# A change to a kernel

A Trainium2 kernel in raw Bass. Each change is traced through the code before it is run; then its result is given, and at the end why.

## The inputs

From the reference program:

~~~python
kernel_name = 'mk_sandwich_d2_jaxref_r8_48b1c0'
~~~

The reference program's inputs, by name, type and shape:

~~~text
L0_attn_x: float32 [2, 1024, 128]
L0_attn_mem: float32 [64, 128]
L0_attn_wq: float32 [128, 128]
L0_attn_wk: float32 [128, 128]
L0_attn_wv: float32 [128, 128]
L0_attn_wo: float32 [128, 128]
L0_attn_w1: float32 [512, 128]
L0_attn_b1: float32 [512]
L0_attn_w2: float32 [128, 512]
L0_attn_b2: float32 [128]
L0_attn_lin1: float32 [128, 128]
L0_attn_lin2: float32 [128, 128]
L0_attn_alpha: float32 []
L0_attn_theta: float32 []
L0_ffn_router_w: float32 [8, 128]
L0_ffn_Wg: float32 [8, 352, 128]
L0_ffn_Wu: float32 [8, 352, 128]
L0_ffn_Wd: float32 [8, 128, 352]
L1_attn_Wd_q_w: float32 [128, 64]
L1_attn_Wd_q_b: float32 [64]
L1_attn_Wu_q_w: float32 [64, 128]
L1_attn_Wu_q_b: float32 [128]
L1_attn_Wq_r_w: float32 [64, 128]
L1_attn_Wq_r_b: float32 [128]
L1_attn_Wk_r_w: float32 [128, 128]
L1_attn_Wk_r_b: float32 [128]
L1_attn_Wd_kv_w: float32 [128, 64]
L1_attn_Wd_kv_b: float32 [64]
L1_attn_Wu_k_w: float32 [64, 128]
L1_attn_Wu_k_b: float32 [128]
L1_attn_Wu_v_w: float32 [64, 128]
L1_attn_Wu_v_b: float32 [128]
L1_attn_Wo_w: float32 [128, 128]
L1_attn_Wo_b: float32 [128]
L1_ffn_W_r: float32 [128, 128]
L1_ffn_W_k: float32 [128, 128]
L1_ffn_W_v: float32 [128, 128]
L1_ffn_mu_r: float32 [128]
L1_ffn_mu_k: float32 [128]
~~~

## The kernel

This version passes the check below. Parts that the changes do not touch are left out, as marked.

~~~python
from contextlib import ExitStack
import numpy as np
import concourse.bass as bass
from concourse import mybir
F32 = mybir.dt.float32
BF16 = mybir.dt.bfloat16
U32 = mybir.dt.uint32
ALU = mybir.AluOpType
ACT = mybir.ActivationFunctionType
AX = mybir.AxisListType
P = 128
B, S, D = 2, 1024, 128
# ... lines 13 to 17 left out
TT = TOK // P
# ... lines 19 to 23 left out
E, TOPK, I = 8, 2, 352
IC = [(0, 128), (128, 128), (256, 96)]
NH1, DH1 = 16, 8
DC = 64
NB = 512
# ... lines 29 to 38 left out
def offsets(pack):
    at, out = 0, {}
# ... lines 41 to 51 left out
def build(nc, packA, packB, packC, x_in, mem, out):
# ... lines 53 to 56 left out
    with ctx:
# ... lines 58 to 69 left out
        ident = w("ident")
        idb = sb("idb", [P, P], BF16)
        X = sb("X", [P, TT, D])
        Y = sb("Y", [P, TT, D])
        epsc = sb("epsc", [P, 1])
        ps = ctx.enter_context(nc.psum_tensor("ps", [P, 8, NB], F32))
# ... lines 76 to 88 left out
def norm_statistics(dve, chain, src, tiles, stats, mv):
    for t in range(tiles):
        last = chain.add(dve.bn_stats(stats[:, t, :], src[:, t, :]))
# ... lines 92 to 95 left out
def residual_norm(nc, sem, ident, ps, X, Y, XNT, epsc, tag, out=None):
    with ExitStack() as c:
# ... lines 98 to 105 left out
        xn_ready, turned, stored = sem(tag + "xn_ready"), sem(tag + "turned"), sem(tag + "stored")
# ... lines 107 to 159 left out
def first_layer(nc, sem, w, ident, idb, ps, X, Y, epsc, WA, WB, packA, packB, x_in, mem,
                loaded_a, loaded_b, loaded_x):
    SCALE = 1.0 / float(np.sqrt(DH0).astype(np.float32))
    with ExitStack() as c0:
# ... lines 164 to 170 left out
        with ExitStack() as c:
# ... lines 172 to 189 left out
            xn_ready, turned, xt_ready = sem("l0_xn_ready"), sem("l0_turned"), sem("l0_xt_ready")
# ... lines 191 to 195 left out
            with nc.Block() as block:
# ... lines 197 to 252 left out
                def _(act):
# ... lines 254 to 262 left out
                    for j in range(5):
# ... lines 264 to 269 left out
                        for h in (0, 1):
                            act.activation(KM[:, h, NB * j:NB * j + n], ps[:, 4 + j % 2, 0:n], ACT.Copy,
                                           scale=w("headmask")[:, h:h + 1]).then_inc(k_out, 1)
# ... lines 273 to 322 left out
            with nc.Block() as block:
                @block.tensor
                def _(pe):
                    pe.wait_ge(cast, 4)
                    for s in range(T0 + 2):
# ... lines 328 to 369 left out
                        if t < T0:
# ... lines 371 to 380 left out
                            for h in range(NH0):
                                hs = slice(DH0 * h, DH0 * (h + 1))
                                ins = pe.matmul(ps[hs, OB, 0:P], V[0:WIN, t + 1, hs], PTB[:, h, :], start=False, stop=True,
                                                tile_position=(0, DH0 * h))
# ... lines 385 to 393 left out
                def _(act):
                    for s in range(T0 + 1):
# ... lines 396 to 410 left out
                        if 0 <= g < T0:
# ... lines 412 to 414 left out
                            act.activation(hT[:, :, :], ps[:, HB, :].rearrange("p (k n) -> p k n", k=HC), ACT.Copy,
                                           scale=0.5).then_inc(q["ht_out"], 1)
# ... lines 417 to 422 left out
                        if 0 <= g < T0:
# ... lines 424 to 426 left out
                            act.activation(errT[:, :], ps[:, EB, P:2 * P], ACT.Copy).then_inc(q["errt_ready"], 1)
                        if t < T0:
# ... lines 429 to 431 left out
                            act.activation(Osb[:, :], ps[:, OB, 0:P], ACT.Copy).then_inc(q["osb_ready"], 1)
                @block.vector
                def _(dve):
                    dve.wait_ge(x_in_ready, 16)
                    for s in range(T0 + 1):
                        t, g = s, s - 1
                        if t < T0:
                            dve.wait_ge(q["s_ready"], t + 1)
# ... lines 440 to 442 left out
                            for k in range(2):
                                dve.tensor_reduce(nmax[:, t % 2, 2 * k:2 * k + 2], ps[:, SB[k], 0:2 * KW].rearrange("p (h k) -> p h k", h=2),
                                                  AX.X, ALU.max, negate=True).then_inc(q["nmax_ready"], 1)
                            dve.wait_ge(q["nmax_ready"], 2 * (t + 1))
                            dve.tensor_scalar(nbias[:, :], nmax[:, t % 2, :], SCALE, None, ALU.mult).then_inc(q["nbias_ready"], 1)
                        if 0 <= g < T0:
# ... lines 449 to 452 left out
                            dve.scalar_tensor_tensor(out=H2[:, :], in0=Th[:, :], scalar=1.0, in1=ps[:, ZB, :],
                                                     op0=ALU.add, op1=ALU.mult).then_inc(q["h_ready"], 1)
                            dve.wait_ge(q["h_ready"], g + 1)
                            dve.scalar_tensor_tensor(out=U[:, :], in0=Th[:, :], scalar=1.0, in1=H2[:, :],
                                                     op0=ALU.subtract, op1=ALU.mult).then_inc(q["u_done"], 1)
                        if t < T0:
                            dve.wait_ge(q["p_ready"], NH0 * (t + 1))
                            dve.reciprocal(rinv[:, :], rowsum[:, :]).then_inc(q["sum_e"], 1)
# ... lines 461 to 463 left out
                            dve.tensor_copy(rwide[:, :, :], rinv[:, :].unsqueeze(2).to_broadcast([P, NH0, DH0])).then_inc(q["rwide_ready"], 1)
                            dve.wait_ge(q["pt_ready"], NH0 * (t + 1))
                            dve.tensor_copy(PTA[:, :, :], ps[:, SB[0], :].rearrange("p (k n) -> p k n", k=NH0)).then_inc(q["pta_out"], 1)
                        if 0 <= g < T0:
# ... lines 468 to 475 left out
                            dve.scalar_tensor_tensor(out=W2[:, :], in0=Th[:, :], scalar=2.0, in1=U[:, :],
                                                     op0=ALU.mult, op1=ALU.subtract).then_inc(q["w_done"], 1)
                        if t < T0:
                            dve.wait_ge(q["osb_ready"], t + 1)
                            dve.tensor_tensor(OT[:, P * t:P * (t + 1)], Osb[:, :], ps[:, OB, P:2 * P], ALU.mult).then_inc(q["ot_ready"], 1)
                        if 0 <= g < T0:
# ... lines 482 to 486 left out
                            dve.scalar_tensor_tensor(out=dz[:, :], in0=W2[:, :], scalar=2.0, in1=ps[:, ZB, :],
                                                     op0=ALU.add, op1=ALU.mult).then_inc(q["dz_ready"], 1)
# ... lines 489 to 497 left out
        updated_mlp(nc, sem, w, ident, ps, XT, OT, dzsum, errsum, G1, G2, Y, loaded_b)
def updated_mlp(nc, sem, w, ident, ps, XT, OT, dzsum, errsum, G1, G2, Y, loaded_b):
    with ExitStack() as c:
# ... lines 501 to 515 left out
        g_psum, tanh_ready, mg_ready, turned, y_ready = (sem("um_g_psum"), sem("um_tanh_ready"), sem("um_mg_ready"),
# ... lines 517 to 520 left out
        with nc.Block() as block:
            @block.vector
            def _(dve):
# ... lines 524 to 534 left out
                dve.scalar_tensor_tensor(out=w1n[:, :], in0=G1, scalar=nth[:, 2:3], in1=w1k[:, :],
                                         op0=ALU.mult, op1=ALU.add).then_inc(new_ready, 1)
                dve.wait_ge(bsum_ready, 1)
                dve.scalar_tensor_tensor(out=b1n[:, :], in0=ps[:, 0, 0:HC], scalar=nth[:, 2:3], in1=b1k[:, :],
                                         op0=ALU.mult, op1=ALU.add).then_inc(new_ready, 1)
                dve.scalar_tensor_tensor(out=b2n[:, :], in0=ps[:, 0, HC:HC + 1], scalar=nth[:, 0:1], in1=b2k[:, :],
                                         op0=ALU.mult, op1=ALU.add).then_inc(new_ready, 1)
                dve.wait_ge(g2t_ready, 1)
                dve.scalar_tensor_tensor(out=w2n[:, :], in0=ps[:, 1, :], scalar=nth[:, 1:2], in1=w2k[:, :],
                                         op0=ALU.mult, op1=ALU.add).then_inc(new_ready, 1)
                for j in range(NJ):
# ... lines 546 to 552 left out
                    dve.scalar_tensor_tensor(out=a1[:, :], in0=t1[:, :], scalar=1.0, in1=swaT[:, :],
                                             op0=ALU.add, op1=ALU.mult).then_inc(a_done, 1)
                    dve.wait_ge(tanh_ready, 2 * j + 2)
                    dve.wait_ge(mem_ready, j + 1)
                    dve.scalar_tensor_tensor(out=a2[:, :], in0=t2[:, :], scalar=1.0, in1=memT[:, :],
                                             op0=ALU.add, op1=ALU.mult).then_inc(a_done, 1)
                    dve.wait_ge(a_done, 2 * j + 2)
                    if j:
                        dve.wait_ge(turned, j)
                    dve.tensor_tensor(mg[:, :], a1[:, :], a2[:, :], ALU.add).then_inc(mg_ready, 1)
            @block.tensor
            def _(pe):
# ... lines 565 to 582 left out
                for j in range(NJ):
                    if j:
                        pe.wait_ge(swa_ready, j)
                    pe.matmul(ps[:, 5, :], w("woT"), OT[:, cols[j]:cols[j] + NB], start=True, stop=True).then_inc(swa_psum, 1)
# ... lines 587 to 601 left out
                    ins.then_inc(turned, 1)
# ... lines 603 to 605 left out
            def _(act):
                act.wait_ge(new_ready, 4)
                for j in range(NJ):
# ... lines 609 to 619 left out
                    act.activation(t1[:, :], ps[:, 6, :], ACT.Tanh, scale=0.5).then_inc(tanh_ready, 1)
                    act.wait_ge(g_psum, 2 * j + 2)
                    act.activation(t2[:, :], ps[:, 7, :], ACT.Tanh, scale=0.5).then_inc(tanh_ready, 1)
                    act.wait_ge(turned, j + 1)
                    act.activation(Y[:, 4 * j:4 * j + 4, :], ps[:, 0, :].rearrange("p (t d) -> p t d", d=D), ACT.Copy,
                                   scale=0.5).then_inc(y_ready, 1)
                act.wait_ge(y_ready, NJ)
def wait(eng, sem, value):
    if isinstance(value, int) and value <= 0:
        return
    eng.wait_ge(sem, value)
def experts(nc, sem, w, ident, ps, XNT, Y, loaded_b, WC, packC, loaded_c):
    with ExitStack() as c:
# ... lines 633 to 639 left out
        with nc.Block() as block:
# ... lines 641 to 650 left out
            def _(act):
                act.wait_ge(d_ready, 1)
                act.activation(ee[:, :, :], dd[:, :, :], ACT.Exp).then_inc(e_ready, 1)
# ... lines 654 to 682 left out
        gu_ready, silu_ready, h_ready, turned, ht_out, down_done, y_out, staged, padded = (
            sem("ex_" + n) for n in "gu_ready silu_ready h_ready turned ht_out down_done y_out staged padded".split())
# ... lines 685 to 688 left out
        with nc.Block() as block:
            @block.tensor
            def _(pe):
# ... lines 692 to 709 left out
                def body(i, first, last):
                    for u in range(U):
# ... lines 712 to 719 left out
                        ins.then_inc(turned, 1)
# ... lines 721 to 727 left out
            def _(act):
# ... lines 729 to 732 left out
                def out_of_psum(i, u):
                    wait(act, turned, U * i + u + 1)
                    wait(act, down_done, U * i + u - 1)
                    act.activation(hT[:, u % 2, :, :], ps[:, TB + u % 2, 0:3 * P].rearrange("p (k n) -> p k n", k=3),
                                   ACT.Copy).then_inc(ht_out, 1)
                def body(i, first):
                    for u in range(U):
                        silu(i, u)
                        if not (first and u == 0):
# ... lines 742 to 747 left out
            def _(dve):
                dve.wait_ge(padded, 1)
                def tile_out(i, k):
                    wait(dve, down_done, U * i + E * (k + 1))
                    dve.tensor_copy(Y[:, bass.ds(2 * i + k, 1), :], ps[:, YB + k % 2, 0:D].unsqueeze(1)).then_inc(y_out, 1)
                def body(i, first):
                    for u in range(U):
                        wait(dve, silu_ready, U * i + u + 1)
                        wait(dve, turned, U * i + u - 1)
                        wait(dve, staged, 2 * (2 * i + u // E + 1))
                        dve.scalar_tensor_tensor(out=h[:, u % 2, 0:I], in0=ps[:, UB + u % 2, 0:I],
                                                 scalar=cs[:, u // E, u % E:u % E + 1], in1=sg[:, u % 2, :],
                                                 op0=ALU.mult, op1=ALU.mult).then_inc(h_ready, 1)
                        if u == 2 and not first:
# ... lines 762 to 770 left out
            def _(pool):
                pool.memset(h[:, :, I:3 * P], 0.0).then_inc(padded, 1)
                def body(i):
                    for k in range(2):
                        wait(pool, gu_ready, E * (2 * i + k - 1))
                        pool.tensor_copy(xs[:, k, :], XNT[:, bass.ds(P * (2 * i + k), P)]).then_inc(staged, 1)
                        wait(pool, h_ready, E * (2 * i + k - 1))
                        pool.tensor_copy(cs[:, k, :].unsqueeze(1), COMB[:, bass.ds(2 * i + k, 1), :]).then_inc(staged, 1)
# ... lines 779 to 781 left out
def second_attention(nc, sem, w, ident, idb, ps, XNT, Y, loaded_c):
    NG = B * NH1 // 4
    KC = S // P
    SCALE = 1.0 / float(np.sqrt(np.float32(NH1 + DC + DC)))
    NR, MR = 9 * DH1, 96
    KR = MR + 3
    NQ = 3
    with ExitStack() as c0:
        def sb(name, shape, dt=F32):
            return c0.enter_context(nc.sbuf_tensor("sa_" + name, shape, dt))
        VA = sb("VA", [P, NG, KC, 4, DH1 + 1])
        ATT = sb("ATT", [P, B, KC, 4, 4 * DH1])
        parts_q = nc.dram_tensor("parts_q", [NG, 3, 4 * DH1, S], BF16, kind="Internal").ap()
        parts_k = nc.dram_tensor("parts_k", [NG, 3, 4 * DH1, S], BF16, kind="Internal").ap()
        QS, KS = sb("QS", [P, NQ, 4, S], BF16), sb("KS", [P, NQ, 4, S], BF16)
        rows_set, parts_out, att_ready = sem("sa_rows_set"), sem("sa_parts_out"), sem("sa_att_ready")
        with ExitStack() as c:
            def sbi(name, shape, dt=F32):
                return c.enter_context(nc.sbuf_tensor("sp_" + name, shape, dt))
            CT = sbi("CT", [P, NB])
            r1, r2, r3, qk = (sbi(n, [P, NB]) for n in ("r1", "r2", "r3", "qk"))
            rest = sbi("rest", [P, NB])
            SPL = sbi("SPL", [P, 2, 3, NB], BF16)
            ct_psum, ct_ready, q_psum, k_psum, v_psum, q_read, k_read, v_read, dve_done, split = (
                sem("sp_" + n) for n in "ct_psum ct_ready q_psum k_psum v_psum q_read k_read v_read dve_done split".split())
            NJ = TOK // NB
            with nc.Block() as block:
                @block.gpsimd
                def _(pool):
                    pool.memset(VA[:, :, :, :, DH1:DH1 + 1], 1.0).then_inc(rows_set, 1)
                    k = 0
                    for n in range(NQ):
                        for dst, a, b, value in ((QS, 64, MR, 0.0), (KS, 64, MR, 0.0), (KS, MR, KR, 1.0)):
# ... lines 815 to 818 left out
                def _(pe):
                    pe.wait_ge(loaded_c, 16)
                    for j in range(NJ):
                        x = XNT[:, NB * j:NB * (j + 1)]
# ... lines 823 to 844 left out
                def _(dve):
# ... lines 846 to 849 left out
                    for j in range(NJ):
                        pos = slice(NB * (j % 2), NB * (j % 2 + 1))
                        cos, sin = w("cos")[:, pos], w("sin")[:, pos]
                        for k, (bank, psum, read, bs) in enumerate((((1, 2, 3), q_psum, q_read, ("b_uq", "b_qr", "b_qr_sw")),
                                                                    ((4, 5, 6), k_psum, k_read, ("b_uk", "b_kr", "b_kr_sw")))):
                            dve.wait_ge(psum, j + 1)
                            chain.add(dve.scalar_tensor_tensor(out=r1[:, :], in0=ps[:, bank[1], :], scalar=w(bs[1]), in1=cos,
                                                               op0=ALU.add, op1=ALU.mult))
                            then(dve.scalar_tensor_tensor(out=r2[:, :], in0=ps[:, bank[2], :], scalar=w(bs[2]), in1=sin,
                                                          op0=ALU.add, op1=ALU.mult))
                            ins = dve.scalar_tensor_tensor(out=r3[:, :], in0=ps[:, bank[0], :], scalar=w(bs[0]), in1=r1[:, :],
                                                           op0=ALU.add, op1=ALU.add)
                            ins.then_inc(read, 1)
                            dve.wait_ge(read, j + 1)
                            then(dve.tensor_tensor(qk[:, :], r3[:, :], r2[:, :], ALU.add))
                            wait(dve, parts_out, 16 * 8 * j)
                            then(dve.tensor_copy(SPL[:, k, 0, :], qk[:, :]))
                            then(dve.tensor_tensor(rest[:, :], qk[:, :], SPL[:, k, 0, :], ALU.subtract))
                            then(dve.tensor_copy(SPL[:, k, 1, :], rest[:, :]))
                            dve.tensor_tensor(SPL[:, k, 2, :], rest[:, :], SPL[:, k, 1, :], ALU.subtract).then_inc(split, 1)
                            dve.wait_ge(split, 2 * j + k + 1)
                        dve.wait_ge(v_psum, j + 1)
                        b, kc = j // 2, 4 * (j % 2)
                        for n in range(4):
                            ins = dve.tensor_tensor(VA[:, 4 * b:4 * b + 4, kc + n, :, 0:DH1],
                                                    ps[:, 7, P * n:P * (n + 1)].rearrange("p (g h d) -> p g h d", h=4, d=DH1),
                                                    w("b_uv_row").rearrange("p (g h d) -> p g h d", h=4, d=DH1), ALU.add)
                            if n < 3:
                                chain.add(ins)
                        ins.then_inc(v_read, 1)
                    dve.wait_ge(v_read, NJ)
                @block.sync
                def _(sp):
                    for j in range(NJ):
                        b, pos = j // 2, slice(NB * (j % 2), NB * (j % 2 + 1))
                        for k, parts in enumerate((parts_q, parts_k)):
                            sp.wait_ge(split, 2 * j + k + 1)
                            for g in range(4):
                                sp.dma_start(parts[4 * b + g, :, :, pos].rearrange("i f n -> f i n"),
                                             SPL[4 * DH1 * g:4 * DH1 * (g + 1), k, :, :]).then_inc(parts_out, 16)
                    sp.wait_ge(parts_out, 16 * 8 * NJ)
        VG = sb("VG", [P, KC, 4, 32])
        PR = sb("PR", [P, 2, 4, S])
        OU = sb("OU", [P, S])
        MX = sb("MX", [P, 4, KC, 2])
        NM, R1, R2 = sb("NM", [P, KC]), sb("R1", [P, KC]), sb("R2", [P, KC])
        MS = sb("MS", [P, 2, KC, KR], BF16)
        RD = sb("RD", [P, KC, 4])
# ... lines 898 to 927 stand in the diff
                sp.wait_ge(rows_set, 1 + 3 * NQ)
                def stack(g):
                    wait(sp, stacked, 16 * NSTACK * g)
                    if not (isinstance(g, int) and g < NQ):
                        sp.wait_ge(st_ready, item_count(g - NQ, IT - 1))
                    for i in range(3):
                        for j in range(3):
                            r = DH1 * (3 * i + j)
                            for dst, parts, k in ((QS, parts_q, i), (KS, parts_k, j)):
                                src = parts[g, k, :, :] if isinstance(g, int) else parts[bass.ds(g, 1), k, :, :].rearrange("o f n -> (o f) n")
                                sp.dma_start(dst[r:r + DH1, bass.ds(g % NQ, 1), :, :].rearrange("d o h n -> d (o h) n"),
                                             src.rearrange("(h d) n -> d h n", d=DH1)).then_inc(stacked, 16)
                for g in range(NQ):
                    stack(g)
                with sp.Fori(NQ, NG) as g:
                    stack(g)
            @block.gpsimd
            def _(pool):
                pool.memset(VG[:, :, :, :], 0.0).then_inc(zeroed, 1)
                pool.memset(MS[:, :, :, :], 0.0).then_inc(zeroed, 1)
                pool.wait_ge(zeroed, 2)
                def values(g):
                    wait(pool, pv_done, KC * g)
                    pool.tensor_copy(VG[:, :, :, 0:DH1 + 1],
                                     VA[:, bass.ds(g, 1), :, :, :].rearrange("p o k h d -> p (o k) h d")).then_inc(vg_ready, 1)
                values(0)
                with pool.Fori(1, NG) as g:
                    values(g)
            @block.tensor
            def _(pe):
                pe.wait_ge(zeroed, 2)
                def row_scores(g, x):
# ... lines 960 to 1077 stand in the diff
                    dve.wait_ge(small_done, base + 1)
                    dve.tensor_copy(MS[:, par, :, MR:MR + 1], NM[:, :].unsqueeze(2)).then_inc(small_done, 1)
                    dve.wait_ge(small_done, base + 2)
                    dve.tensor_tensor(R1[:, :].unsqueeze(2), NM[:, :].unsqueeze(2), MS[:, par, :, MR:MR + 1], ALU.subtract).then_inc(small_done, 1)
                    dve.wait_ge(small_done, base + 3)
                    dve.tensor_copy(MS[:, par, :, MR + 1:MR + 2], R1[:, :].unsqueeze(2)).then_inc(small_done, 1)
# ... lines 1084 to 1106 stand in the diff
                body(0, True, False)
# ... lines 1108 to 1115 stand in the diff
            @block.tensor
            def _(pe):
                for j in range(TT // 4):
                    wait(pe, t_out, j - 1)
                    for n in range(4):
                        b, qt = (4 * j + n) // KC, (4 * j + n) % KC
                        ins = pe.transpose(ps[:, j % 2, P * n:P * (n + 1)], ATT[:, b, qt, :, :].rearrange("p g f -> p (g f)"), ident)
                    ins.then_inc(t_ready, 1)
                    pe.wait_ge(t_out, j + 1)
                    wait(pe, y_ready, j - 1)
                    for n in range(4):
                        ins = pe.matmul(ps[:, 2 + j % 2, P * n:P * (n + 1)], attT[:, j % 2, n, :], w("WoL1"), start=True, stop=True)
                    ins.then_inc(o_ready, 1)
            @block.scalar
            def _(act):
                for j in range(TT // 4):
                    act.wait_ge(t_ready, j + 1)
                    wait(act, o_ready, j - 1)
                    act.activation(attT[:, j % 2, :, :], ps[:, j % 2, :].rearrange("p (t d) -> p t d", d=P), ACT.Copy).then_inc(t_out, 1)
            @block.vector
            def _(dve):
                for j in range(TT // 4):
                    dve.wait_ge(o_ready, j + 1)
                    dve.tensor_tensor(Y[:, 4 * j:4 * j + 4, :], ps[:, 2 + j % 2, :].rearrange("p (t d) -> p t d", d=D),
                                      w("b_o_row").unsqueeze(1).to_broadcast([P, 4, D]), ALU.add).then_inc(y_ready, 1)
                dve.wait_ge(y_ready, TT // 4)
def channel_mix(nc, sem, w, ident, ps, XNT, Y):
    NJ = TOK // NB
    with ExitStack() as c:
        def sb(name, shape, dt=F32):
            return c.enter_context(nc.sbuf_tensor("cm_" + name, shape, dt))
        om = sb("om", [P, 2])
        pr, pk = sb("pr", [P, TOK]), sb("pk", [P, TOK])
        xr, xk = sb("xr", [P, TOK]), sb("xk", [P, TOK])
        r, kr, ka, o = sb("r", [P, 2, NB]), sb("kr", [P, 2, NB]), sb("ka", [P, 2, NB]), sb("o", [P, 2, NB])
        one_minus, shifted, zero, mixed = sem("cm_one_minus"), sem("cm_shifted"), sem("cm_zero"), sem("cm_mixed")
        rk_ready, r_out, k_out, ka_ready, v_ready, o_ready, turned, y_ready = (
            sem("cm_" + n) for n in "rk_ready r_out k_out ka_ready v_ready o_ready turned y_ready".split())
        with nc.Block() as block:
            @block.vector
            def _(dve):
                dve.tensor_scalar(om[:, 0:1], w("mu_r"), -1.0, 1.0, ALU.mult, ALU.add).then_inc(one_minus, 1)
                dve.tensor_scalar(om[:, 1:2], w("mu_k"), -1.0, 1.0, ALU.mult, ALU.add).then_inc(one_minus, 1)
                dve.wait_ge(one_minus, 2)
                dve.wait_ge(zero, 4)
                for b in range(B):
                    for n, dst in enumerate((pr, pk)):
                        dve.tensor_scalar(dst[:, S * b + 1:S * (b + 1)], XNT[:, S * b:S * (b + 1) - 1], om[:, n:n + 1], None,
                                          ALU.mult).then_inc(shifted, 1)
                for b in range(B):
                    for h in range(2):
                        a = S * b + NB * h
                        dve.wait_ge(shifted, 2 * (b + 1))
                        for mu, p, x in (("mu_r", pr, xr), ("mu_k", pk, xk)):
                            dve.scalar_tensor_tensor(out=x[:, a:a + NB], in0=XNT[:, a:a + NB], scalar=w(mu), in1=p[:, a:a + NB],
                                                     op0=ALU.mult, op1=ALU.add).then_inc(mixed, 1)
                for j in range(NJ):
                    dve.wait_ge(k_out, j + 1)
                    wait(dve, v_ready, j - 1)
                    dve.tensor_tensor(ka[:, j % 2, :], kr[:, j % 2, :], kr[:, j % 2, :], ALU.mult).then_inc(ka_ready, 1)
                    dve.wait_ge(v_ready, j + 1)
                    dve.wait_ge(r_out, j + 1)
                    wait(dve, turned, j - 1)
                    dve.tensor_tensor(o[:, j % 2, :], r[:, j % 2, :], ps[:, 4 + j % 2, :], ALU.mult).then_inc(o_ready, 1)
            @block.gpsimd
            def _(pool):
                for b in range(B):
                    for dst in (pr, pk):
                        pool.memset(dst[:, S * b:S * b + 1], 0.0).then_inc(zero, 1)
            @block.tensor
            def _(pe):
                def rk(j):
# ... lines 1188 to 1190 left out
                    pe.matmul(ps[:, j % 2, :], w("W_rT"), xr[:, NB * j:NB * (j + 1)], start=True, stop=True)
                    pe.matmul(ps[:, 2 + j % 2, :], w("W_kT"), xk[:, NB * j:NB * (j + 1)], start=True, stop=True).then_inc(rk_ready, 1)
                rk(0)
                for j in range(NJ):
# ... lines 1195 to 1201 left out
                    for n in range(4):
                        ins = pe.transpose(ps[:, 6 + j % 2, P * n:P * (n + 1)], o[:, j % 2, P * n:P * (n + 1)], ident)
                    ins.then_inc(turned, 1)
            @block.scalar
            def _(act):
                for j in range(NJ):
# ... lines 1208 to 1212 left out
                    act.wait_ge(turned, j + 1)
                    act.activation(Y[:, 4 * j:4 * j + 4, :], ps[:, 6 + j % 2, :].rearrange("p (t d) -> p t d", d=D),
                                   ACT.Copy).then_inc(y_ready, 1)
                act.wait_ge(y_ready, NJ)
def _packed(pack, parts):
    cols = []
    for name, n in pack:
# ... lines 1220 to 1222 left out
        cols.append(full)
    return np.ascontiguousarray(np.concatenate(cols, axis=1))
def _layout(x):
# ... lines 1226 to 1233 left out
    g = {k: np.asarray(v) for k, v in x.items()}
# ... lines 1235 to 1238 left out
    a = {
        "masks": masks, "ones3": ones3,
        "woT": g["L0_attn_wo"].T, "wqT": g["L0_attn_wq"].T, "wkT": g["L0_attn_wk"].T, "wvT": g["L0_attn_wv"].T,
        "ident": np.eye(P, dtype=np.float32),
# ... lines 1243 to 1257 left out
    angle = (np.arange(S, dtype=np.float32)[:, None] * theta[None, :]).astype(np.float64)
# ... lines 1259 to 1261 left out
    q = {k[8:]: v for k, v in g.items() if k.startswith("L1_attn_")}
# ... lines 1263 to 1281 left out
def kernel(**inputs):
    import concourse.bacc as bacc
    from concourse.bass_utils import run_bass_kernel_spmd
    pack_a, pack_b, pack_c = _layout({k: v for k, v in inputs.items() if k not in ("L0_attn_x", "L0_attn_mem")})
# ... lines 1286 to 1294 left out
~~~

## The check

Each version is built for the chip and then run in the instruction-level simulator with its race detector on. The run must end, and the outputs must be finite and agree with the reference within bounds. A version can fail by a data race, a semaphore race, a deadlock, NaN or inf, wrong values, a read of memory that it has not written, or a refusal by the build. The simulator fills memory that was never written with NaN and refuses most reads of bytes that still belong to an earlier tile.

## Change 1, to the kernel above

~~~diff
--- before.py
+++ after.py
@@ -898,30 +898,38 @@
         (st_ready, st_used, pv_done, s_ready, smax_done, ms_ready, stacked, vg_ready, ou_ready, turned, small_done,
          rd_ready, zeroed) = (sem("sm_" + n) for n in
                               "st_ready st_used pv_done s_ready smax_done ms_ready stacked vg_ready ou_ready turned small_done rd_ready zeroed".split())
-        IT = 4 * KC + 4
-        ST, PV = 2, 6
+        SLOTS = 4 * KC
+        IT = SLOTS + 4
+        ST, PV = 4, 6
         NSTACK = 18
+        NQR = S // 4
         def items(last):
             out = []
-            for kc in range(KC):
-                for h in range(4):
-                    out.append(("scores", kc, h))
-                    if kc == 0 and h == 1:
-                        out.append(("maxima", 0, 3))
-                    if kc in (2, 4, 6) and h == 2 and not last:
-                        out.append(("maxima", 1, kc // 2 - 1))
+            for s in range(SLOTS):
+                out.append(("scores", s // 4, s % 4))
+                if s == 2:
+                    out.append(("maxima", 0, 3))
+                if s in (10, 18, 26) and not last:
+                    out.append(("maxima", 1, s // 8 - 1))
             return out
-        def item_count(g, k):
-            return IT * g + 3 + k + 1
-        def bank_of(k):
-            return ST + 2 * ((k + 1) % 2)
+        def item_count(g, k, half=1):
+            return 2 * (IT * g + 3 + k) + half + 1
+        def slot_count(g, s, half=1, last=False):
+            return item_count(g, items(last).index(("scores", s // 4, s % 4)), half)
         def maxima_item(g, h):
             if h == 3:
-                return item_count(g, 2)
+                return item_count(g, 3)
             if isinstance(g, int) and g == 0:
-                return h + 1
-            k = [n for n, it in enumerate(items(False)) if it == ("maxima", 1, h)][0]
-            return item_count(g - 1, k)
+                return 2 * (h + 1)
+            return item_count(g - 1, items(False).index(("maxima", 1, h)))
+        def sums_in_slot(s):
+            if s in (1, 2, 3, 4):
+                return [(1, KC - 1, s - 1)]
+            if s in (6, 7, 8):
+                return [(0, 0, s - 6)]
+            if s == 9:
+                return [(0, 0, 3), (0, 1, 0)]
+            return [(0, (s - 5) // 4, (s - 5) % 4)] if s > 9 else []
         with nc.Block() as block:
             @block.sync
             def _(sp):
@@ -960,118 +968,120 @@
                     h, qt, par = x // KC, x % KC, g % NQ
                     if x == 0:
                         wait(pe, stacked, 16 * NSTACK * (g + 1))
+                    wait(pe, smax_done, SLOTS * g + x - 1)
                     for n in range(2):
-                        wait(pe, smax_done, 8 * KC * g + 2 * x + n - 1)
-                        pe.matmul(ps[:, n, :], QS[0:MR, bass.ds(par, 1), h, P * qt:P * (qt + 1)].rearrange("p o n -> p (o n)"),
-                                  KS[0:MR, bass.ds(par, 1), h, NB * n:NB * (n + 1)].rearrange("p o n -> p (o n)"),
-                                  start=True, stop=True).then_inc(s_ready, 1)
-                def maxima_rows(g, h, at, bank):
+                        ins = pe.matmul(ps[:, 2 * (x % 2) + n, :], QS[0:MR, bass.ds(par, 1), h, P * qt:P * (qt + 1)].rearrange("p o n -> p (o n)"),
+                                        KS[0:MR, bass.ds(par, 1), h, NB * n:NB * (n + 1)].rearrange("p o n -> p (o n)"),
+                                        start=True, stop=True)
+                    ins.then_inc(s_ready, 1)
+                def maxima_rows(g, h, at):
                     wait(pe, ms_ready, 4 * g + h + 1)
-                    wait(pe, st_used, at - 2)
-                    for qt in range(KC):
-                        ins = pe.matmul(ps[0:KR, bank + qt // 4, P * (qt % 4):P * (qt % 4 + 1)], MS[:, h % 2, qt, :], idb[:, :],
-                                        start=True, stop=True)
-                    ins.then_inc(st_ready, 1)
-                def key_scores(g, kc, h, at, bank):
+                    for n in range(2):
+                        wait(pe, st_used, at + n - 2)
+                        for qt in range(4 * n, 4 * n + 4):
+                            ins = pe.matmul(ps[0:KR, ST + n, P * (qt % 4):P * (qt % 4 + 1)], MS[:, h % 2, qt, :], idb[:, :],
+                                            start=True, stop=True)
+                        ins.then_inc(st_ready, 1)
+                def key_scores(g, kc, h, at):
                     par = g % NQ
                     if kc == 0:
                         wait(pe, st_used, maxima_item(g, h))
-                    wait(pe, st_used, at - 2)
                     for n in range(2):
-                        ins = pe.matmul(ps[:, bank + n, :], KS[0:KR, bass.ds(par, 1), h, P * kc:P * (kc + 1)].rearrange("p o n -> p (o n)"),
-                                        QS[0:KR, bass.ds(par, 1), h, NB * n:NB * (n + 1)].rearrange("p o n -> p (o n)"),
-                                        start=True, stop=True)
-                    ins.then_inc(st_ready, 1)
-                def values(g, kc, n, last=False):
-                    if n == 0:
-                        k = max(m for m, it in enumerate(items(last)) if it[0] == "scores" and it[1] == kc)
-                        wait(pe, st_used, item_count(g, k))
-                        if kc == 0:
-                            wait(pe, vg_ready, g + 1)
-                            wait(pe, rd_ready, 2 * g)
+                        wait(pe, st_used, at + n - 2)
+                        pe.matmul(ps[:, ST + n, :], KS[0:KR, bass.ds(par, 1), h, P * kc:P * (kc + 1)].rearrange("p o n -> p (o n)"),
+                                  QS[0:KR, bass.ds(par, 1), h, NB * n:NB * (n + 1)].rearrange("p o n -> p (o n)"),
+                                  start=True, stop=True).then_inc(st_ready, 1)
+                def values(g, kc, q, last=False):
+                    if q == 0:
+                        wait(pe, st_used, slot_count(g, 4 * kc + 3, 1, last))
+                    if kc == 0:
+                        wait(pe, vg_ready, g + 1)
+                        wait(pe, rd_ready, 4 * (g - 1) + (4 if q > 1 else 2))
                     for h in range(4):
-                        ins = pe.matmul(ps[32 * h:32 * (h + 1), PV + n, :], VG[:, kc, h, :], PR[:, kc % 2, h, NB * n:NB * (n + 1)],
-                                        start=(kc == 0), stop=(kc == KC - 1), tile_position=(0, 32 * h))
-                    if n == 1:
-                        ins.then_inc(pv_done, 1)
-                def turn(g):
-                    wait(pe, ou_ready, g + 1)
-                    for qt in range(KC):
-                        ins = pe.transpose(ps[:, PV + qt // 4, P * (qt % 4):P * (qt % 4 + 1)], OU[:, P * qt:P * (qt + 1)], ident)
+                        ins = pe.matmul(ps[32 * h:32 * (h + 1), PV + q // 2, NQR * (q % 2):NQR * (q % 2 + 1)], VG[:, kc, h, :],
+                                        PR[:, kc % 2, h, NQR * q:NQR * (q + 1)], start=(kc == 0 and q % 2 == 0),
+                                        stop=(kc == KC - 1), tile_position=(0, 32 * h), skip_group_check=True)
+                    ins.then_inc(pv_done, 1)
+                def turn(g, n):
+                    wait(pe, ou_ready, 2 * g + n + 1)
+                    for qt in range(4):
+                        ins = pe.transpose(ps[:, PV + n, P * qt:P * (qt + 1)], OU[:, NB * n + P * qt:NB * n + P * (qt + 1)], ident)
                     ins.then_inc(turned, 1)
                 def body(g, first, last):
+                    s = 0
                     for k, (kind, kc, h) in enumerate(items(last)):
-                        at, bank = item_count(g, k), bank_of(k)
+                        at = item_count(g, k, 0)
                         if kind == "maxima":
-                            maxima_rows(g + kc, h, at, bank)
+                            maxima_rows(g + kc, h, at)
                             continue
-                        key_scores(g, kc, h, at, bank)
+                        if s in (4, 6) and not first:
+                            turn(g - 1, s // 2 - 2)
+                        for back, chunk, q in sums_in_slot(s):
+                            if not (first and back):
+                                values(g - back, chunk, q, last and not back)
+                        key_scores(g, kc, h, at)
                         if not last:
-                            row_scores(g + 1, 4 * kc + h)
-                        if h in (1, 3):
-                            n = h // 2
-                            if kc == 0 and not first:
-                                values(g - 1, KC - 1, n)
-                            if kc > 1:
-                                values(g, kc - 1, n, last)
-                        if (kc, h) == (1, 1) and not first:
-                            turn(g - 1)
-                        if (kc, h) in ((1, 3), (2, 0)):
-                            values(g, 0, kc - 1, last)
+                            row_scores(g + 1, s)
+                        s += 1
                 for h in range(4):
                     for qt in range(KC):
                         row_scores(0, KC * h + qt)
                     if h:
-                        maxima_rows(0, h - 1, h, ST + 2 * ((h - 1) % 2))
+                        maxima_rows(0, h - 1, 2 * h - 1)
                 body(0, True, False)
                 with pe.Fori(1, NG - 1) as g:
                     body(g, False, False)
                 body(NG - 1, False, True)
+                for q in range(4):
+                    values(NG - 1, KC - 1, q, True)
                 for n in range(2):
-                    values(NG - 1, KC - 1, n, True)
-                turn(NG - 1)
+                    turn(NG - 1, n)
             @block.scalar
             def _(act):
-                def rows_out(g, h, at, bank):
-                    act.wait_ge(st_ready, at)
-                    act.activation(QS[MR:KR, bass.ds(g % NQ, 1), h, :],
-                                   ps[MR:KR, bank:bank + 2, :].rearrange("p a n -> p (a n)").unsqueeze(1), ACT.Copy).then_inc(st_used, 1)
-                def sums_out(g):
-                    wait(act, pv_done, KC * (g + 1))
-                    wait(act, turned, g)
-                    act.activation(OU[:, :], ps[:, PV:PV + 2, :].rearrange("p a n -> p (a n)"), ACT.Copy).then_inc(ou_ready, 1)
+                def rows_out(g, h, at):
+                    for n in range(2):
+                        act.wait_ge(st_ready, at + n)
+                        act.activation(QS[MR:KR, bass.ds(g % NQ, 1), h, NB * n:NB * (n + 1)], ps[MR:KR, ST + n, :].unsqueeze(1),
+                                       ACT.Copy).then_inc(st_used, 1)
+                def sums_out(g, n):
+                    wait(act, pv_done, SLOTS * g + 4 * (KC - 1) + 2 * (n + 1))
+                    wait(act, turned, 2 * (g - 1) + n + 1)
+                    act.activation(OU[:, NB * n:NB * (n + 1)], ps[:, PV + n, :], ACT.Copy).then_inc(ou_ready, 1)
                 def body(g, first, last):
+                    s = 0
                     for k, (kind, kc, h) in enumerate(items(last)):
-                        at, bank = item_count(g, k), bank_of(k)
+                        at = item_count(g, k, 0)
                         if kind == "maxima":
-                            rows_out(g + kc, h, at, bank)
+                            rows_out(g + kc, h, at)
                             continue
-                        act.wait_ge(st_ready, at)
-                        wait(act, pv_done, KC * g + kc - 1)
-                        act.activation(PR[:, kc % 2, h, :], ps[:, bank:bank + 2, :].rearrange("p a n -> p (a n)"), ACT.Exp,
-                                       scale=SCALE).then_inc(st_used, 1)
-                        if kc == 0 and h == 3 and not first:
-                            sums_out(g - 1)
+                        for n in range(2):
+                            act.wait_ge(st_ready, at + n)
+                            wait(act, pv_done, SLOTS * g + 4 * (kc - 2) + 2 * (n + 1))
+                            act.activation(PR[:, kc % 2, h, NB * n:NB * (n + 1)], ps[:, ST + n, :], ACT.Exp,
+                                           scale=SCALE).then_inc(st_used, 1)
+                        if s in (3, 5) and not first:
+                            sums_out(g - 1, (s - 3) // 2)
+                        s += 1
                 for h in range(3):
-                    rows_out(0, h, h + 1, ST + 2 * (h % 2))
+                    rows_out(0, h, 2 * h + 1)
                 body(0, True, False)
                 with act.Fori(1, NG - 1) as g:
                     body(g, False, False)
                 body(NG - 1, False, True)
-                sums_out(NG - 1)
+                for n in range(2):
+                    sums_out(NG - 1, n)
             @block.vector
             def _(dve):
                 dve.wait_ge(zeroed, 2)
                 def row_maxima(g, x):
                     h, qt = x // KC, x % KC
-                    for n in range(2):
-                        wait(dve, s_ready, 8 * KC * g + 2 * x + n + 1)
-                        if qt == 0:
-                            wait(dve, small_done, 4 * (4 * g + h) - 12)
-                        dve.tensor_reduce(MX[:, h, qt, n:n + 1], ps[:, n, :], AX.X, ALU.max).then_inc(smax_done, 1)
+                    wait(dve, s_ready, SLOTS * g + x + 1)
+                    if qt == 0:
+                        wait(dve, small_done, 4 * (4 * g + h) - 12)
+                    dve.tensor_reduce(MX[:, h, qt, :], ps[:, 2 * (x % 2):2 * (x % 2) + 2, :], AX.X, ALU.max).then_inc(smax_done, 1)
                 def split_maxima(g, h):
                     par, base = h % 2, 4 * (4 * g + h)
-                    wait(dve, smax_done, 8 * KC * g + 2 * KC * (h + 1))
+                    wait(dve, smax_done, SLOTS * g + KC * (h + 1))
                     if not (isinstance(g, int) and g == 0 and h < 2):
                         wait(dve, st_ready, maxima_item(g, h - 2) if h >= 2 else maxima_item(g - 1, h + 2))
                     dve.tensor_reduce(NM[:, :], MX[:, h, :, :], AX.X, ALU.max, negate=True).then_inc(small_done, 1)
@@ -1084,23 +1094,23 @@
                     dve.wait_ge(small_done, base + 4)
                     dve.tensor_tensor(MS[:, par, :, MR + 2:MR + 3], R1[:, :].unsqueeze(2), MS[:, par, :, MR + 1:MR + 2],
                                       ALU.subtract).then_inc(ms_ready, 1)
-                def divide(g):
-                    wait(dve, turned, g + 1)
-                    sums = ps[:, PV:PV + 2, :].rearrange("p a (q h d) -> p (a q) h d", h=4, d=32)
-                    dve.reciprocal(RD[:, :, :].unsqueeze(3), sums[:, :, :, DH1:DH1 + 1]).then_inc(rd_ready, 1)
-                    dve.wait_ge(rd_ready, 2 * g + 1)
-                    dve.tensor_tensor(ATT[:, bass.ds(g // 4, 1), :, bass.ds(g % 4, 1), :].rearrange("p o q r (h d) -> p (o q r) h d", h=4),
-                                      sums[:, :, :, 0:DH1], RD[:, :, :].unsqueeze(3).to_broadcast([P, KC, 4, DH1]),
-                                      ALU.mult).then_inc(rd_ready, 1)
+                def divide(g, n):
+                    wait(dve, turned, 2 * g + n + 1)
+                    sums = ps[:, PV + n, :].rearrange("p (q h d) -> p q h d", h=4, d=32)
+                    rd = RD[:, 4 * n:4 * n + 4, :].unsqueeze(3)
+                    dve.reciprocal(rd, sums[:, :, :, DH1:DH1 + 1]).then_inc(rd_ready, 1)
+                    dve.wait_ge(rd_ready, 4 * g + 2 * n + 1)
+                    dve.tensor_tensor(ATT[:, bass.ds(g // 4, 1), 4 * n:4 * n + 4, bass.ds(g % 4, 1), :].rearrange("p o q r (h d) -> p (o q r) h d", h=4),
+                                      sums[:, :, :, 0:DH1], rd.to_broadcast([P, 4, 4, DH1]), ALU.mult).then_inc(rd_ready, 1)
                 def body(g, first, last):
-                    for x in range(4 * KC):
+                    for x in range(SLOTS):
                         if not last:
                             row_maxima(g + 1, x)
                             if x % KC == KC - 1:
                                 split_maxima(g + 1, x // KC)
-                        if x == 6 and not first:
-                            divide(g - 1)
-                for x in range(4 * KC):
+                        if x in (4, 6) and not first:
+                            divide(g - 1, x // 2 - 2)
+                for x in range(SLOTS):
                     row_maxima(0, x)
                     if x % KC == KC - 1:
                         split_maxima(0, x // KC)
@@ -1108,8 +1118,9 @@
                 with dve.Fori(1, NG - 1) as g:
                     body(g, False, False)
                 body(NG - 1, False, True)
-                divide(NG - 1)
-                dve.wait_ge(rd_ready, 2 * NG)
+                for n in range(2):
+                    divide(NG - 1, n)
+                dve.wait_ge(rd_ready, 4 * NG)
         attT = sb("attT", [P, 2, 4, P])
         t_ready, t_out, o_ready, y_ready = sem("so_t_ready"), sem("so_t_out"), sem("so_o_ready"), sem("so_y_ready")
         with nc.Block() as block:
~~~

### Trace

**Step 1. Hunks in order.**
- Hunk 1 (898): adds `SLOTS = 32`, keeps `IT` at 36, and sets `ST` to 4 with `PV` still 6. Items count two halves each. New names are `NQR = 256`, `slot_count`, `sums_in_slot`; `bank_of` goes.
- Hunk 2, tensor: row scores use banks 0 to 3 with one `s_ready` per x. Maxima rows and key scores use banks 4 and 5 with one `st_ready` per half. Values go by quarter q, each incrementing `pv_done`. `turn` goes by half.
- Hunk 2, scalar: `rows_out`, Exp and `sums_out` go by half, with new `pv_done` thresholds.
- Hunk 2, vector: one two-bank reduce per x into `MX[:, h, qt, :]`.
- Hunk 3, vector: `divide` goes by half, with `rd_ready` 4 per group.
- Hunk 4: the closing divides and `rd_ready` 4·NG.
- The gpsimd and sync blocks lie between the hunks and are unchanged.

**Step 2. Row scores and maxima.** Row score x writes banks 2(x%2) and 2(x%2)+1 after `smax_done` >= 32g+x-1. The previous user of that pair is x-2, whose reduce is increment number 32g+x-1. At x=0, g=1 the wait is 31, and x=30 of group 0 is increment 31. `s_ready` sits on the second matmul, and matmuls complete in program order. The reduce reads [P,2,512] into [P,2]; the Trainium skill ("Advanced Engine Details and Errata") says one instruction may read several PSUM banks. The counts close this.

**Step 3. ST halves.** The prologue gives counts 1 to 6. Group 0, item 0 has at=7. Half n writes bank 4+n after `st_used` >= at+n-2, and the previous user of bank 4+n has count at+n-2. `items` holds 36 entries: `("maxima",0,3)` is at index 3 and `("maxima",1,0)` at index 12. `maxima_item(0,3)` = 2(3+3)+2 = 14: 6 prologue, 6 for three scores, 2 for the maxima. That matches. In the prologue `2 * h - 1` on PE gives 1, 3, 5, and `2 * h + 1` on ACT gives 1, 3, 5.

**Step 4. MS and MX reuse.** `split_maxima(1,0)` waits for `st_ready` 6, the second half of maxima 2. `split_maxima(1,1)` waits for 14, which PE reaches after s=2, well before x=15. Both readers of the MS slot are finished by then. The MX wait `4 * (4 * g + h) - 12` equals the fourth `small_done` of the same h one group earlier, after the reduce that read MX.

**Step 5. PV accumulation flags.** q=0 starts bank 6 and q=2 starts bank 7, per quadrant 32h. q=1 and q=3 write without a start into columns 256 to 511 of the same bank. The Trainium skill ("PSUM — Partial Sum Buffer") says a `first_mm` clears bits over the whole bank on the quadrants it writes, so q=1 overwrites and later chunks add. Before kc=0, q 0 and 1 wait for `rd_ready` 4(g-1)+2 and q 2 and 3 for 4(g-1)+4, the divide of their own bank. The flags are sound.

**Step 6. Is every (chunk, quarter) issued?** `sums_in_slot` gives:
- s=1..4: previous group's chunk 7, q 0..3 (4 calls).
- s=6..8: chunk 0, q 0..2 (3 calls).
- s=9: (0,3) and (1,0) (2 calls).
- s=10: (10-5)//4=1, remainder 1, so (1,1). s=13: (2,0).
- s=31: 26//4=6, remainder 2, so (6,2).

Slots 10 to 31 give 22 calls, and the total is 31. (6,3) would fall at s=32, which does not exist, and s=0 returns `[]`. The quarter is never issued, while `pv_done` thresholds assume 32 per group.

**Step 7. Consequence of the missing quarter.** After body(0), `pv_done` is 27. In body(1), s=1..4 bring it to 31. ACT at group 1, s=4 (kc=1), n=1 waits for `SLOTS * g + 4 * (kc - 2) + 2 * (n + 1)` = 32-4+4 = 32. PE's next value is at s=6. At s=5, key_scores with n=1 needs `st_used` from ACT's s=4, n=1. ACT waits on PE and PE on ACT, so the run cannot end. This is a certain deadlock, at group 1, s=4/5.

**Step 8. The other consumer of `pv_done`.** The gpsimd block still has
`wait(pool, pv_done, KC * g)`
ahead of `pool.tensor_copy(VG[:, :, :, 0:DH1 + 1], ...)`. `pv_done` used to rise once per chunk, 8 per group. Now `ins.then_inc(pv_done, 1)` follows every quarter. For g=1 the wait is 8. In group 0, chunk 0 gives 1 to 4 (s=6..9) and chunk 1 gives 5 to 8 (s=9..12). Pool is therefore released after s=12 of group 0.

**Step 9. Does anything else hold pool back?** `values(1)` on pool has only that wait. It rewrites columns 0 to 8 of every chunk and head in VG. PE still has chunk 2 at s=13 through chunk 6 at s=31, reading `VG[:, kc, h, :]`. PE's only wait on pool's copies into VG is `vg_ready` >= g+1 at kc=0, which is 1 and already met by `values(0)`. Neither direction is ordered: pool's write of chunks 2 to 7 and PE's reads of the same bytes are unsynchronised. Next, `values(2)` waits for 16, reached at s=20 of group 0, and overwrites again.

**Step 10. Remaining places.** `turn(g-1,0)` at s=4 waits for `ou_ready` 2g-1. ACT's `sums_out` after s=3 waits for 32(g-1)+30, which is 30 for g=1, reached at s=3. `divide` follows row x=4 and waits for `turned` 2(g-1)+1, and PE turns before row_scores x=4. These hold until the stall. ATT's half slice has 1·4·1 rows by h and 8, matching [P,4,4,8]. Shapes and engines are legal: gpsimd touches no PSUM.

**Step 11. Ranking.** Two faults are certain. The VG race arises in group 0 just after s=12, when pool is released at `pv_done` 8 and PE goes on to chunk 2. The deadlock comes only in group 1 at s=4/5. With the race detector on during the run, the VG overwrite should be met first. If the detector reported only after a completed run, the stall would show instead. The forecast is a data race on VG.

Verdict before the run: it fails with a data race (chance of passing: 2 in 100).

### Result

The version failed with a data race.

~~~text
RaceCondition: Single-core race (core 0)
WRITE(sa_VG) without proper synchronization with prior op READ(sa_VG) which is PE instruction #2031, but this WRITE is only synchronized with PE instructions through #2026.
Prior Instruction I-5118 :  PE Matmult wait:S[sm_st_used]>=34 out=[dt.float32@ps_set+3072:[[4096, 32], [1, 256]]] in=[dt.float32@sa_PR_set:[[8192, 128], [1, 256]], dt.float32@sa_VG_set+256:[[1024, 128], [1, 32]]] start_tensor_calc=False stop_tensor_calc=False tile_size=(128, 32) tile_position=(0, 0) 
Current Instruction I-4823 :  PL TensorCopy out=[dt.float32@sa_VG_set:[[1024, 128], [32, 32], [1, 9]]] in=[dt.float32@sa_VA_set:R[Pool_tmp_4828][[2304, 128], [1, 288]]]  update:S[sm_vg_ready]++1
~~~

## Trying a fix

Steps 8 and 9 found the printed race: I-4823 is pool's VG copy, released at `pv_done` 8, and I-5118 reads VG at offset 256, chunk 2, quarter 0. The wait needs 32 counts per group. Steps 6 and 7 found the hidden stall: quarter (6,3) must also be issued.

~~~diff
--- before.py
+++ after.py
@@ -930,4 +930,6 @@
             if s == 9:
                 return [(0, 0, 3), (0, 1, 0)]
+            if s == SLOTS - 1:
+                return [(0, KC - 2, 2), (0, KC - 2, 3)]
             return [(0, (s - 5) // 4, (s - 5) % 4)] if s > 9 else []
         with nc.Block() as block:
@@ -956,5 +958,5 @@
                 pool.wait_ge(zeroed, 2)
                 def values(g):
-                    wait(pool, pv_done, KC * g)
+                    wait(pool, pv_done, SLOTS * g)
                     pool.tensor_copy(VG[:, :, :, 0:DH1 + 1],
                                      VA[:, bass.ds(g, 1), :, :, :].rearrange("p o k h d -> p (o k) h d")).then_inc(vg_ready, 1)
~~~

Pool now waits for all 32 value quarters of the preceding group. The last comes at slot 4 of the next group, ahead of the `vg_ready` wait at slot 6, so no cycle arises. Slot 31 issues (6,2) and (6,3) in count order, which gives ACT its 32 at group 1, slot 4. The remaining risk is a fault in later groups that the race hid; the recounted `rd_ready`, `turned` and `st_ready` thresholds hold. Chance of passing: 90 in 100.

The patched version stopped with an error in the simulator.

~~~text
ValueError: sem-ge-reg wait on semaphore #216 (sm_turned) compares with register Activation_tmp_7205 = -1, which the hardware reads as unsigned 4294967295. A wait value must be between 0 and 2147483647.
~~~

### A second try, on top of the first

The run reports no VG race or stall before stopping on another fault, which the first race hid. `sm_turned` is compared with an Activation register holding -1. Inside `act.Fori(1, NG - 1)`, `sums_out(g - 1, (s - 3) // 2)` waits for `2 * (g - 1) + n + 1` in terms of its own argument. At loop g=1 that argument is a register 0, so n=0 gives -2+0+1 = -1 and n=1 gives 0. `wait` skips only Python integers at or below zero. Change 1 set this off; the replaced wait was `g`, never negative. A repair must order each OU half after the preceding group's turn of it without a negative threshold. `2 * g` counts both earlier turns and starts at 0. The other printed register thresholds, recounted at their first loop value, are nonnegative.

~~~diff
--- before.py
+++ after.py
@@ -1048,5 +1048,5 @@
                 def sums_out(g, n):
                     wait(act, pv_done, SLOTS * g + 4 * (KC - 1) + 2 * (n + 1))
-                    wait(act, turned, 2 * (g - 1) + n + 1)
+                    wait(act, turned, 2 * g)
                     act.activation(OU[:, NB * n:NB * (n + 1)], ps[:, PV + n, :], ACT.Copy).then_inc(ou_ready, 1)
                 def body(g, first, last):
~~~

For n=1 the threshold is unchanged. For n=0 it rises by one, to a turn that PE issues at slot 6 of the preceding loop group, well before ACT reaches slot 3, so no cycle is added. The first register value is 0, which the message allows. The closing calls wait for 14, all issued inside the last body. What remains is a fault that only later groups or the numeric comparison would show. Chance of passing: 90 in 100.

The patched version passed the check.

The passing run confirms the three hunks together; none was run alone, and the patched version was not run on a chip. The patch cures the faults and gives up nothing: `pv_done` already implies `turned` at `2 * g`. The first forecast's "`turned` [...] thresholds hold" is false: one was -1. Of the 14 turns, 12 precede the last body. "The other printed register thresholds" is shown for `second_attention` only; `experts` has left-out loop starts.

## Why change 1 failed

The rule comes from the code and the first message: a wait orders a write only after the reads that its count covers. Before the change, 8 increments per group made `KC * g` cover all eight chunks.

The second rule comes from the second message: a register threshold must not be negative, because the hardware reads it as unsigned. Python's `value <= 0` test protects integers only. The old `wait(act, turned, g)` was safe, since its smallest register value was 0.

A chip would be harmed by the first fault too: engines synchronize only through semaphores, and none orders these bytes, so PE could multiply by the next group's values. The missing quarter alone would stall it in group 1 at slot 4/5, but the -1 threshold, read as unsigned, would stop ACT earlier, after its Exp of slot 3.

The trace in hindsight. The forecast was right. Steps 8 and 9 decided it, and they hold.

Step 6 also holds from the code. Step 7 is right that the counts of `pv_done` cannot meet, but wrong about where the run would stop: in group 1, ACT meets the -1 wait in `sums_out` after slot 3, before its slot 4 wait for 32. So PE would wait for `ou_ready` in `turn` at slot 4, and `pv_done` would stay at 30. Step 10's "These hold until the stall" is false for the same reason: it checked the `pv_done` wait of `sums_out` but not the `turned` wait on the next line, at the first loop value. Step 11 repeats the stall at s=4/5 and its fallback, a stall as the reported failure, is false too: the simulator refuses the negative threshold first. The stall of the missing quarter was never run: the race came first, and the first patch mended both. The result also bears out step 11's ranking: the race was reported before any stall.

To carry over. When a change makes a semaphore count more finely, recompute the threshold of every waiter, including those on engines whose blocks the diff leaves alone, and evaluate each register threshold at the first loop value, since a helper that skips negative integers does not skip negative registers. Also count the calls that a new schedule table yields against the increments that the waits assume.
